# A change to a kernel

A Trainium2 kernel in raw Bass. Each change is traced through the code before it is run; then its result is given, and at the end why.

## The inputs

The reference program's inputs, by name, type and shape:

~~~text
x: float32 [128, 64, 384]
adj: float32 [128, 64, 64]
L0_gnn_W_left: float32 [2, 384, 384]
L0_gnn_W_right: float32 [2, 384, 384]
L0_gnn_W_lin: float32 [2, 384, 384]
L0_gnn_b_lin: float32 [2, 384]
L0_gnn_ln_a: float32 [2, 384]
L0_gnn_ln_b: float32 [2, 384]
L1_gnn_Wl: float32 [2, 384, 384]
L1_gnn_bl: float32 [2, 384]
L1_gnn_Ws: float32 [2, 384, 384]
L1_gnn_bs: float32 [2, 384]
L1_gnn_Wr: float32 [2, 384, 384]
L1_gnn_br: float32 [2, 384]
L1_gnn_ln_w: float32 [2, 384]
L1_gnn_ln_b: float32 [2, 384]
~~~

## The kernel

This version passes the check below. Parts that the changes do not touch are left out, as marked.

~~~python
from contextlib import ExitStack
import numpy as np
import concourse.bass as bass
from concourse import mybir
ALU = mybir.AluOpType
ACT = mybir.ActivationFunctionType
AX = mybir.AxisListType
F32 = mybir.dt.float32
F32R = mybir.dt.float32r
BF16 = mybir.dt.bfloat16
P = 128
NT = 4
# ... lines 13 to 15 left out
RING = 4
# ... lines 17 to 27 left out
def nth(i, unit, per, k):
    return i * (UNITS * per) + (unit * per + k + 1)
# ... lines 30 to 33 left out
class Shared:
    def __init__(self, nc, ctx, H, layers):
        self.H = H
        self.KO = KO = H // P
        self.HC = H + 2
        def sb(name, shape, dt=F32):
            return ctx.enter_context(nc.sbuf_tensor("b_" + name, shape, dt))
# ... lines 41 to 46 left out
        self.z = [sb(f"z{s}", [P, NT, self.HC]) for s in range(STREAMS)]
        self.bias = sb("bias", [P, 3, layers, H])
# ... lines 49 to 54 left out
        self.turn = [ctx.enter_context(nc.psum_tensor(f"b_turn{n}", [P, 512], F32)) for n in range(2)]
        self.work = [ctx.enter_context(nc.psum_tensor(f"b_work{n}", [P, 512], F32)) for n in range(RING)]
        self.score_ps = ctx.enter_context(nc.psum_tensor("b_score_ps", [P, NT, 2, P], F32))
        self.stored = [ctx.enter_context(nc.semaphore(f"b_stored{s}")) for s in range(STREAMS)]
        self.turned, self.turn_read, self.ht_ready, self.score_full = (
            ctx.enter_context(nc.semaphore("b_" + n)) for n in ("turned", "turn_read", "ht_ready", "score_full"))
        self.eye_ready, self.part_set = (ctx.enter_context(nc.semaphore("b_" + n)) for n in ("eye_ready", "part_set"))
        self.folded, self.next_split, self.next_small, self.bank_free = (
            ctx.enter_context(nc.semaphore("b_" + n)) for n in ("folded", "next_split", "next_small", "bank_free"))
# ... lines 64 to 67 left out
def symmetric_scores(pe, sh, s):
    ht, score_ps = sh.ht[s], sh.score_ps
    for t in range(NT):
        tile = slice(t * P, (t + 1) * P)
        for k in range(sh.KO):
            mm = pe.matmul(score_ps[:, t, :, :], ht[:, k, 0, tile], ht[:, k, :, tile],
                           start=(t % 2 == 0 and k == 0), stop=False, skip_group_check=True)
    mm.then_inc(sh.score_full, 1)
def gated_layers(nc, ctx, sh, x, x_t, adj, adj_t, w_left, w_right, w_lin_t, b_lin, ln_a, ln_b, table, x1,
                 next_w, next_b, next_ln_w, next_ln_b):
    H, KO, HC = sh.H, sh.KO, sh.HC
# ... lines 79 to 81 left out
    LAYERS = w_left.shape[0]
# ... lines 83 to 86 left out
    QB, VB = 2 * KO, NT
    WN = QB + 2 * NT
    assert LAYERS == 2 and WN * UNITS % RING == 0 and UNITS * KO % 2 == 0
# ... lines 90 to 94 left out
    with ExitStack() as overlaid:
        def late(name, shape, dt=F32):
            return ctx.enter_context(nc.sbuf_tensor("g_" + name, shape, dt))
        def sb(name, shape, dt=F32):
            return overlaid.enter_context(nc.sbuf_tensor("g_" + name, shape, dt))
        def sem(name):
            return ctx.enter_context(nc.semaphore("g_" + name))
# ... lines 102 to 121 left out
        bias = sb("bias", [P, LAYERS, H])
# ... lines 123 to 127 left out
        v_full = sb("v_full", [P, NT, H])
# ... lines 129 to 133 left out
        work = sh.work
# ... lines 135 to 138 left out
        V0 = KO * 2 * TOK - NT * HC
        assert V0 >= 2 * TOK
        v_hi = qv_hi[:, V0:].rearrange("p (t h) -> p t h", t=NT)
        v_lo = qv_lo[:, V0:].rearrange("p (t h) -> p t h", t=NT)
        stage = [b[:, 0:KO, 0:H] for b in (v_full, z[0], z[1], x_res[0], x_res[1], z[0])]
# ... lines 144 to 156 left out
        work_full, work_free = sem("work_full"), sem("work_free")
        q_hi_ready, score_full, masked, score_ready = sem("q_hi_ready"), sem("score_full"), sem("masked"), sem("score_ready")
        exp_ready, prob_ready, prob_hi_ready, prob_lo_ready = sem("exp_ready"), sem("prob_ready"), sem("prob_hi_ready"), sem("prob_lo_ready")
        v_hi_ready, v_lo_ready, ones_set = sem("v_hi_ready"), sem("v_lo_ready"), sem("ones_set")
# ... lines 161 to 166 left out
        def query_use(unit, j):
            return unit * WN + (0 if j == 0 else NT + j)
        def value_use(unit, t):
            return unit * WN + NT + QB + t
        def context_use(unit, t):
            return (unit + 1) * WN + 1 + t
        def layer_of(unit):
            return unit % UNITS // STREAMS
        def used(i, use):
            return i * (UNITS * WN) + (use + 1)
        def sync_program(sp):
# ... lines 178 to 184 left out
            def small_loads():
                sp.wait_ge(cleared, 4)
                load_adj(0, 0)
                sp.dma_start(bias[:], b_lin.partition_broadcast(P)).then_inc(bias_in, 16)
# ... lines 189 to 238 left out
            def next_tables():
                for m in range(3):
                    sp.dma_start(sh.bias[:, m], next_b[m].partition_broadcast(P)).then_inc(next_small, 16)
# ... lines 242 to 257 left out
        def tensor_program(pe):
            def turn_block(i, unit, k):
# ... lines 260 to 262 left out
                bank = turn[(s * KO + k) % 2]
                for t in range(NT):
                    mm = pe.transpose(bank[:, t * P:(t + 1) * P], z[s][:, t, k * P:(k + 1) * P], eye)
                mm.then_inc(turned, 1)
            def work_bank(i, use):
                wait(pe, work_free, used(i, use - RING))
                return work[use % RING]
            def query(i, unit, j):
# ... lines 271 to 274 left out
                bank = work_bank(i, query_use(unit, j))
                pairs = [(w[:, layer, d, k, m * P:(m + 1) * P], h[s][:, k, :])
                         for k in range(KO) for w, h in three_products(w_hi, w_lo, ht_hi, ht_lo)]
                for n, (w, h) in enumerate(pairs):
                    mm = pe.matmul(bank[:], w, h, start=(n == 0), stop=(n == len(pairs) - 1))
                return mm
            def scores(i, unit, turn_next):
                s = unit % STREAMS
                pe.wait_ge(work_free, used(i, query_use(unit, QB - 1)))
                wait(pe, score_ready, nth(i, unit, 1, -1))
                for t in range(NT):
                    if t == NT // 2 and turn_next:
                        turn_block(i, unit + 1, 2)
                    pairs = [(h[s][:, m, t * P:(t + 1) * P], q[:, m, t, :, :])
                             for m in range(KO) for h, q in three_products(ht_hi, ht_lo, q_hi, q_lo)]
                    for n, (h, q) in enumerate(pairs):
                        mm = pe.matmul(score_ps[:, t, :, :], h, q, start=(n == 0), stop=(n == len(pairs) - 1))
                mm.then_inc(score_full, 1)
            def value(i, unit, t, uses=1):
                layer, s = divmod(unit % UNITS, STREAMS)
                pe.wait_ge((first_split, second_split)[layer], 3)
                bank = work_bank(i, value_use(unit, t))
                pairs = [(h[s][:, k, t * P:(t + 1) * P], w[:, layer, 2, k, :])
                         for k in range(KO) for h, w in three_products(ht_hi, ht_lo, w_hi, w_lo)]
                for n, (h, w) in enumerate(pairs):
                    mm = pe.matmul(bank[:, 0:H], h, w, start=(n == 0), stop=(n == len(pairs) - 1))
                mm.then_inc(work_full, uses)
            def contexts(i, unit):
                pe.wait_ge(prob_lo_ready, nth(i, unit, 1, 0))
                pe.wait_ge(ones_set, nth(i, unit, 1, 0))
                for t in range(NT):
                    pe.wait_ge(v_lo_ready, nth(i, unit, NT, t))
                    bank = work_bank(i, context_use(unit, t))
                    for n, (p, v) in enumerate(three_products(prob_hi, prob_lo, v_hi, v_lo)):
                        mm = pe.matmul(bank[:, 0:HC], p[:, t, :], v[:, t, :], start=(n == 0), stop=(n == 2))
                    mm.then_inc(work_full, 1)
            def next_turn(k):
# ... lines 312 to 316 left out
                for t in range(NT):
                    mm = pe.transpose(turn[k % 2][:, t * P:(t + 1) * P], x_in[0][:, t, k * P:(k + 1) * P], eye)
                mm.then_inc(sh.turned, 1)
# ... lines 320 to 323 left out
            def one_pass(i, last):
                for unit in range(UNITS):
# ... lines 326 to 334 left out
                    if more:
                        query(i, unit + 1, 0).then_inc(work_full, 1)
# ... lines 337 to 339 left out
                    if more:
                        for j in range(1, QB):
                            query(i, unit + 1, j).then_inc(work_full, 1)
# ... lines 343 to 349 left out
            query(0, 0, 0).then_inc(work_full, 1 + NT)
            for j in range(1, QB):
                query(0, 0, j).then_inc(work_full, 1)
# ... lines 353 to 357 left out
        def scalar_program(act):
            def weight_hi(n):
                act.wait_ge(stage_in[n], 16)
                nc.scalar.activation(weight_halves[n][0], stage[n], ACT.Copy).then_inc(upper_split, 1)
            def next_weight_hi(n):
                act.wait_ge(next_stage_in[n], 16)
                last_use = value_use(1, NT - 1) if n == 2 else query_use(1, QB - 1)
                act.wait_ge(work_full, used(PASSES - 1, last_use))
                nc.scalar.activation(w_hi[:, 0, n], next_stage[n % 2][:], ACT.Copy).then_inc(next_upper, 1)
            def next_turn_out(k):
                act.wait_ge(sh.turned, k + 1)
                nc.scalar.activation(ht_hi[0][:, k, :], turn[k % 2][:], ACT.Copy).then_inc(sh.turn_read, 1)
            def turn_out(i, unit, k):
                layer, s = divmod(unit % UNITS, STREAMS)
                if layer == 0:
                    act.wait_ge(x_loaded[s], 16 * (i + unit // UNITS + 1))
                    nc.scalar.activation(ht_hi[s][:, k, :], xt_in[s][:, k, :], ACT.Copy).then_inc(turn_read, 1)
                else:
                    act.wait_ge(turned, (i * STREAMS + s) * KO + k + 1)
                    for out in (ht_full[:, k, :], ht_hi[s][:, k, :]):
                        op = nc.scalar.activation(out, turn[(s * KO + k) % 2][:], ACT.Relu,
                                                  bias=shift_f[:, k:k + 1], scale=gain_f[:, k:k + 1])
                    op.then_inc(turn_read, 1)
            def query_hi(i, unit, j):
                d, m = divmod(j, KO)
                use = query_use(unit, j)
                act.wait_ge(work_full, used(i, use))
                nc.scalar.activation(q_hi[:, m, :, d, :], work[use % RING][:], ACT.Copy).then_inc(q_hi_ready, 1)
# ... lines 386 to 388 left out
            def probabilities_hi(i, unit):
                act.wait_ge(prob_ready, nth(i, unit, 1, 0))
                nc.scalar.activation(prob_hi[:], prob[:], ACT.Copy).then_inc(prob_hi_ready, 1)
            def value_hi(i, unit, t):
                act.wait_ge(work_free, used(i, value_use(unit, t)))
                nc.scalar.activation(v_hi[:, t, 0:H], v_full[:, t, :], ACT.Copy).then_inc(v_hi_ready, 1)
            def contexts_out(i, unit):
# ... lines 396 to 398 left out
                for t in range(NT):
                    use = context_use(unit, t)
                    act.wait_ge(work_full, used(i, use))
                    nc.scalar.activation(z[s][:, t, :], work[use % RING][:, 0:HC], ACT.Copy).then_inc(ctx_ready, 1)
            def final_normalise(i, s, tiles=NT):
                act.wait_ge(foffset_ready, i * STREAMS + s + 1)
                for t in range(tiles):
                    nc.scalar.activation(z[s][:, t, 0:H], z[s][:, t, 0:H], ACT.Identity, scale=frstd[s][:, t:t + 1],
                                         bias=foffset[s][:, t:t + 1]).then_inc(x1_ready, 1)
            def normalise(i, s):
                act.wait_ge(offset_ready, i * STREAMS + s + 1)
                for t in range(NT):
                    nc.scalar.activation(z[s][:, t, 0:H], z[s][:, t, 0:H], ACT.Identity, scale=rstd[:, t:t + 1],
                                         bias=offset[:, t:t + 1]).then_inc(z_ready, 1)
            def up_to_contexts(i, unit, last):
                more = not (last and unit == UNITS - 1)
                if more and layer_of(unit + 1) == 1:
# ... lines 416 to 421 left out
                value_hi(i, unit, 0)
                value_hi(i, unit, 1)
                probabilities_hi(i, unit)
                value_hi(i, unit, 2)
                if not more:
                    next_turn_out(2)
                value_hi(i, unit, 3)
# ... lines 429 to 431 left out
            def one_pass(i, last):
                for unit in range(UNITS):
# ... lines 434 to 441 left out
                    if more:
                        for j in range(3, QB):
                            query_hi(i, unit + 1, j)
                            if not last and layer_of(unit + 2) == 0:
# ... lines 446 to 454 left out
            weight_hi(0)
            weight_hi(1)
            weight_hi(2)
            query_hi(0, 0, 0)
            for j in range(1, QB):
                query_hi(0, 0, j)
                if j < 4:
                    weight_hi(j + 2)
# ... lines 463 to 467 left out
            nc.scalar.activation(sh.eye_r[:], eye, ACT.Copy).then_inc(sh.eye_ready, 1)
# ... lines 469 to 476 left out
        def gpsimd_program(pool):
            def weight_lo(n):
                pool.wait_ge(upper_split, n + 1)
                hi, lo = weight_halves[n]
                nc.gpsimd.tensor_tensor(lo, stage[n], hi.bitcast(F32), ALU.subtract).then_inc(second_split, 1)
            def x_lo(i, unit):
                s = unit % UNITS
                for k in range(KO):
                    pool.wait_ge(turn_read, nth(i, unit, KO, k))
                    nc.gpsimd.tensor_tensor(ht_lo[s][:, k, :], xt_in[s][:, k, :], ht_hi[s][:, k, :].bitcast(F32),
                                            ALU.subtract).then_inc(x_split, 1)
            def next_weight_lo(n):
                pool.wait_ge(next_upper, n + 1)
                for k in range(KO):
                    op = nc.gpsimd.tensor_tensor(w_lo[:, 0, n, k], next_stage[n % 2][:, k],
                                                 w_hi[:, 0, n, k].bitcast(F32), ALU.subtract)
# ... lines 493 to 498 left out
            def value_lo(i, unit, t):
                pool.wait_ge(v_hi_ready, nth(i, unit, NT, t))
                nc.gpsimd.tensor_tensor(v_lo[:, t, 0:H], v_full[:, t, :], v_hi[:, t, 0:H].bitcast(F32),
                                        ALU.subtract).then_inc(v_lo_ready, 1)
                if t == 0:
                    nc.gpsimd.memset(v_hi[:, :, H:HC].bitcast(F32), 1.0)
                    nc.gpsimd.memset(v_lo[:, :, H:HC].bitcast(F32), 0.0).then_inc(ones_set, 1)
# ... lines 506 to 511 left out
            def one_pass(i, last):
                for unit in range(UNITS):
# ... lines 514 to 519 left out
                    if not last and layer_of(unit + 2) == 0:
# ... lines 521 to 539 left out
            nc.gpsimd.memset(powers[:, 1, 0:2], -0.5).then_inc(work_free, NT)
# ... lines 541 to 559 left out
        def vector_program(dve):
            def weight_lo(n):
                dve.wait_ge(upper_split, n + 1)
                hi, lo = weight_halves[n]
                nc.vector.tensor_tensor(lo, stage[n], hi.bitcast(F32), ALU.subtract).then_inc(first_split, 1)
            def first_x_lo(k):
                dve.wait_ge(turn_read, k + 1)
                nc.vector.tensor_tensor(ht_lo[0][:, k, :], xt_in[0][:, k, :], ht_hi[0][:, k, :].bitcast(F32),
                                        ALU.subtract).then_inc(x_split, 1)
            def turn_lo(i, unit, k):
                s = unit - STREAMS
                dve.wait_ge(turn_read, nth(i, unit, KO, k))
                nc.vector.tensor_tensor(ht_lo[s][:, k, :], ht_full[:, k, :], ht_hi[s][:, k, :].bitcast(F32),
                                        ALU.subtract).then_inc(ht_ready, 1)
            def next_turn_lo(k):
                dve.wait_ge(sh.turn_read, k + 1)
                nc.vector.tensor_tensor(ht_lo[0][:, k, :], turn[k % 2][:], ht_hi[0][:, k, :].bitcast(F32),
                                        ALU.subtract).then_inc(sh.ht_ready, 1)
            def query_lo(i, unit, j):
                d, m = divmod(j, KO)
                dve.wait_ge(q_hi_ready, nth(i, unit, QB, j))
                bank = work[query_use(unit, j) % RING][:].rearrange("p (t i) -> p t i", t=NT)
                op = nc.vector.tensor_tensor(q_lo[:, m, :, d, :], bank, q_hi[:, m, :, d, :].bitcast(F32),
                                             ALU.subtract)
                op.then_inc(work_free, 1)
            def mask_scores(i, unit):
# ... lines 586 to 592 left out
                nc.vector.tensor_tensor(score_l[:], score_l[:], score_r[:], ALU.add).then_inc(score_ready, 1)
            def probabilities(i, unit):
                s = unit % STREAMS
                dve.wait_ge(exp_ready, nth(i, unit, 1, 0))
                nc.vector.tensor_tensor(prob[:], prob[:], a_tr[s][:], ALU.mult).then_inc(prob_ready, 1)
            def probabilities_lo(i, unit):
                dve.wait_ge(prob_hi_ready, nth(i, unit, 1, 0))
                nc.vector.tensor_tensor(prob_lo[:], prob[:], prob_hi[:].bitcast(F32), ALU.subtract)\
                    .then_inc(prob_lo_ready, 1)
            def biased_value(i, unit, t, uses=1):
                layer = unit % UNITS // STREAMS
                use = value_use(unit, t)
                dve.wait_ge(work_full, used(i, use))
                nc.vector.tensor_tensor(v_full[:, t, :], work[use % RING][:, 0:H],
                                        bias[:, layer, :], ALU.add).then_inc(work_free, uses)
            def context_stats(i, unit, t, more=True):
                dve.wait_ge(ctx_ready, nth(i, unit, NT, t))
                nc.vector.bn_stats(stats[:, t, :], work[context_use(unit, t) % RING][:, 0:H])\
                    .then_inc(work_free if more else sh.bank_free, 1)
            def variances(i, unit, more=True):
                layer, s = divmod(unit, STREAMS)
                if more:
                    dve.wait_ge(work_free, used(i, context_use(unit, NT - 1)))
                else:
                    dve.wait_ge(sh.bank_free, NT)
                nc.vector.tensor_scalar(denom[:], z[s][:, :, H], 1e-10, EPS, ALU.add, ALU.mult)
# ... lines 619 to 624 left out
            def deviations(i, unit):
                layer = unit // STREAMS
                dve.wait_ge(sigma_ready, nth(i, unit, 1, 0))
                nc.vector.tensor_tensor(denom[:], denom[:], sigma[:], ALU.add).then_inc(denom_ready, 1)
# ... lines 629 to 634 left out
            def gain_and_shift(i, s, t):
                nc.vector.scalar_tensor_tensor(z[s][:, t, 0:H], z[s][:, t, 0:H], mv[:, t, 0:1], gain[:],
                                               ALU.subtract, ALU.mult).then_inc(gained, 1)
                dve.wait_ge(gained, i * (STREAMS * NT) + s * NT + t + 1)
                nc.vector.scalar_tensor_tensor(z[s][:, t, 0:H], z[s][:, t, 0:H], rstd[:, t:t + 1], shift[:],
                                               ALU.mult, ALU.add).then_inc(scaled, 1)
            def add_residual(i, s, tiles=range(NT)):
                dve.wait_ge(res_loaded[s], 16 * (i + 1))
                for t in tiles:
                    dve.wait_ge(scaled, i * (STREAMS * NT) + s * NT + t + 1)
                    nc.vector.scalar_tensor_tensor(z[s][:, t, 0:H], z[s][:, t, 0:H], 0.0, x_res[s][:, t, :],
                                                   ALU.max, ALU.add).then_inc(summed, 1)
# ... lines 647 to 649 left out
            def final_var(i, s):
# ... lines 651 to 656 left out
                nc.vector.tensor_tensor(fvar[:], fvar[:], fmv[:, :, 1], ALU.add).then_inc(fvar_ready, 1)
# ... lines 658 to 661 left out
            def one_pass(i, last):
                for unit in range(UNITS):
                    more = not (last and unit == UNITS - 1)
                    layer, s = divmod(unit, STREAMS)
                    if more:
                        variances(i, unit)
                        deviations(i, unit)
                        for j in range(1, QB):
                            query_lo(i, unit + 1, j)
                            if layer == 1 and j in (2, 3):
                                gain_and_shift(i, s, j - 2)
                        if layer == 1:
                            gain_and_shift(i, s, 2)
                            gain_and_shift(i, s, 3)
                        up_to_contexts(i, unit + 1, last, s if layer == 1 else None)
            def up_to_contexts(i, unit, last, s):
                more = not (last and unit == UNITS - 1)
                turn_next = more and layer_of(unit + 1) == 1
# ... lines 680 to 692 left out
                probabilities(i, unit)
# ... lines 694 to 697 left out
                probabilities_lo(i, unit)
# ... lines 699 to 728 left out
            class Tail:
# ... lines 730 to 736 left out
                def gain_and_shift(t):
                    gain_and_shift(*end, t)
# ... lines 739 to 751 left out
def softmax_layers(nc, ctx, sh, gated, x1, adj_t, w_nbr_t, table, out):
    H, KO, HC = sh.H, sh.KO, sh.HC
    const, w_hi, w_lo, x_in, a_tr = sh.const, sh.w_hi, sh.w_lo, sh.x_in, sh.a_tr
    bias, gain_f, shift_f, gain, shift = sh.bias, sh.gain_f, sh.shift_f, sh.gain, sh.shift
# ... lines 756 to 759 left out
    eye_r, part = sh.eye_r, sh.part
    LAYERS = w_nbr_t[0].shape[0]
    PASSES = x1.shape[0] // (TOK * STREAMS)
    SCALE = float(H) ** -0.5
    SIDES = 3
# ... lines 765 to 771 stand in the diff
    out_v = out.rearrange("a n h -> (a n) h").rearrange("(i s t p) h -> i s p t h", s=STREAMS, t=NT, p=P)
    adj_t_v = adj_t.rearrange("(i s t b) r c -> i s b r t c", s=STREAMS, t=NT, b=2)
    gated_sync, gated_tensor, gated_scalar, gated_gpsimd, gated_vector = gated
    with ExitStack() as block_ctx:
        def sb(name, shape, dt=F32):
            return ctx.enter_context(nc.sbuf_tensor("s_" + name, shape, dt))
        def sem(name):
            return ctx.enter_context(nc.semaphore("s_" + name))
        keep = [[sb(f"keep{s}{n}", [P, NT, P]) for n in range(3)] for s in range(STREAMS)]
# ... lines 781 to 787 stand in the diff
        prob_lo = [sb(f"prob_lo{n}", [P, NT, P], F32R) for n in range(2)]
        power = sb("power", [P, NT])
        row_max = sb("row_max", [P, NT])
        exp_bias = sb("exp_bias", [P, NT])
        exp_sum = [sb(f"exp_sum{n}", [P, NT]) for n in range(2)]
# ... lines 793 to 804 left out
        FIRST = 1
        work = sh.work[FIRST:] + sh.work[:FIRST]
# ... lines 807 to 811 left out
        stage_in = [sem(f"stage_in{n}") for n in range(SIDES)]
        upper_split, split = sem("upper_split"), sem("split")
        x_copied = [sem(f"x_copied{s}") for s in range(STREAMS)]
        power_set = sem("power_set")
        keep_ready = [sem(f"keep_ready{s}") for s in range(STREAMS)]
        work_full, work_free = sem("work_full"), sh.bank_free
        part_copied, folded = sem("part_copied"), sh.folded
        max_ready, bias_ready, sums_ready = sem("max_ready"), sem("bias_ready"), sem("sums_ready")
# ... lines 820 to 826 stand in the diff
        offset_ready, foffset_ready = sem("offset_ready"), sem("foffset_ready")
        normed, gained, scaled, summed, fstats_ready = sem("normed"), sem("gained"), sem("scaled"), sem("summed"), sem("fstats_ready")
        fmean_ready, fvar_ready, frstd_ready, out_ready = sem("fmean_ready"), sem("fvar_ready"), sem("frstd_ready"), sem("out_ready")
        last_ready, own_gained, own_scaled = sem("last_ready"), sem("own_gained"), sem("own_scaled")
        def value_job(j):
            return divmod(j, SIDES)
        before = [16 * (PASSES + 1) for _ in range(STREAMS)]
        def freed(i, unit, j):
            return nth(i, unit, WN, j) + RING
        def layer_of(unit):
            return unit % UNITS // STREAMS
# ... lines 838 to 842 left out
        def _(sp):
# ... lines 844 to 859 left out
            sp.wait_ge(split, SIDES)
# ... lines 861 to 889 left out
        def _(pe):
            gated_tensor(pe)
            def turn_block(i, unit, k):
# ... lines 893 to 902 left out
                bank = turn[(unit * KO + k) % 2]
                for t in range(NT):
                    mm = pe.transpose(bank[:, t * P:(t + 1) * P], src[:, t, k * P:(k + 1) * P], eye)
                mm.then_inc(turned, 1)
            def work_bank(i, unit, j):
                pe.wait_ge(work_free, freed(i, unit, j - RING))
                return work[(unit * WN + j) % RING]
# ... lines 910 to 913 left out
            def fold_parts(i, unit):
                pe.wait_ge(part_copied, nth(i, unit, 1, 0))
                for bank in (0, 2):
                    pe.matmul(score_ps[:, bank:bank + 2, 0, :], eye_r[:], part[:, bank:bank + 2, :],
                              start=False, stop=False, skip_group_check=True)
                for t in range(NT):
                    mm = pe.matmul(score_ps[:, t, 0, :], part[:, t, :], eye_r[:], start=False,
                                   stop=(t == NT - 1), skip_group_check=True)
                mm.then_inc(folded, 1)
            def turn_exponentials(i, unit):
                pe.wait_ge(sums_ready, nth(i, unit, 1, 0))
                for t in range(NT):
                    mm = pe.transpose(turn[0][:, t * P:(t + 1) * P], expo[:, t, :], eye)
                mm.then_inc(exp_turned, 1)
            def values(i, unit, j):
                layer, s = divmod(unit, STREAMS)
# ... lines 930 to 945 stand in the diff
                    for n, (p, v) in enumerate(pairs):
                        mm = pe.matmul(bank[:, 0:HC], p, v, start=(n == 0), stop=(n == len(pairs) - 1))
                    mm.then_inc(work_full, 1)
            def one_pass(i, last):
                for unit in range(UNITS):
# ... lines 951 to 954 left out
                    if layer_of(unit) == 1:
# ... lines 956 to 970 left out
            pe.wait_ge(sh.next_split, SIDES)
# ... lines 972 to 975 left out
        def _(act):
            gated_contexts_out, gated_normalise = gated_scalar(act)
            def weight_hi(n):
                act.wait_ge(stage_in[n], 16)
                nc.scalar.activation(w_hi[:, 1, n], stage[n], ACT.Copy).then_inc(upper_split, 1)
            def turn_out(i, unit, k):
                layer, s = divmod(unit % UNITS, STREAMS)
                act.wait_ge(turned, nth(i, unit, KO, k))
                bank = turn[(unit * KO + k) % 2]
                if layer == 0:
                    nc.scalar.activation(ht_hi[s][:, k, :], bank[:], ACT.Copy).then_inc(turn_read, 1)
                else:
                    for out_ in (ht_hi[s][:, k, :], bank[:]):
                        op = nc.scalar.activation(out_, bank[:], ACT.Relu, bias=shift_f[:, k:k + 1],
                                                  scale=gain_f[:, k:k + 1])
                    op.then_inc(turn_read, 1)
            def copy_part(i, unit):
                act.wait_ge(score_full, nth(i, unit, 1, 0))
                for b in range(2):
                    h = slice(b * HALF, (b + 1) * HALF)
                    op = nc.scalar.activation(part[h, :, h], score_ps[h, :, 1, h], ACT.Copy)
                op.then_inc(part_copied, 1)
            def exponentials(i, unit):
                if layer_of(unit) == 0:
# ... lines 1000 to 1004 left out
                for t in range(NT):
                    shifted = dict(bias=exp_bias[:, t:t + 1]) if layer_of(unit) == 1 else {}
                    op = nc.scalar.activation(expo[:, t, :], score_ps[:, t, 0, :], ACT.Exp, scale=SCALE,
                                              accum_out=exp_sum[unit % 2][:, t:t + 1], **shifted)
                op.then_inc(sums_ready, 1)
            def probabilities_hi(i, unit):
# ... lines 1011 to 1021 stand in the diff
                    nc.scalar.activation(z[s][:, t, 0:H], z[s][:, t, 0:H], ACT.Identity, scale=frstd[s][:, t:t + 1],
                                         bias=foffset[s][:, t:t + 1]).then_inc(out_ready, 1)
            def normalise(i, unit, more):
                layer, s = divmod(unit, STREAMS)
                act.wait_ge(offset_ready, nth(i, unit, 1, 0))
                for t in range(NT if layer == 0 or more else LAST_GT):
# ... lines 1028 to 1045 stand in the diff
                    copy_part(i, unit + 1)
            def one_pass(i, last, first=False):
                for unit in range(UNITS):
                    more = not (last and unit == UNITS - 1)
                    if more:
                        first_half(i, unit + 1)
                    normalise(i, unit, more)
                    if more:
                        second_half(i, unit + 1, not (last and unit == UNITS - 2), first and unit == 0)
                    if unit >= STREAMS:
                        final_normalise(i, unit - STREAMS, tiles=NT if more else NT // 2)
            act.wait_ge(sh.part_set, 1)
# ... lines 1058 to 1073 stand in the diff
            with act.Fori(1, PASSES - 1) as i:
                one_pass(i, False)
            one_pass(PASSES - 1, True)
        @block.gpsimd
        def _(pool):
            gated_roots, gated_final_roots = gated_gpsimd(pool)
            def weight_lo(n):
                pool.wait_ge(upper_split, n + 1)
                for k in range(KO):
                    op = nc.gpsimd.tensor_tensor(w_lo[:, 1, n, k], stage[n][:, k], w_hi[:, 1, n, k].bitcast(F32),
                                                 ALU.subtract)
                op.then_inc(split, 1)
            def masks(i, s, first=False):
                pool.wait_ge(adj_loaded[s], 32 * (i + 1))
                if not first:
                    pool.wait_ge(own_ready, nth(i, 2 + s - UNITS, 1, 0))
# ... lines 1090 to 1100 stand in the diff
                    pool.wait_ge(keep_ready[s], i + unit // UNITS + 1)
                    pool.wait_ge(sums_ready, nth(i, unit, 1, 0))
                else:
                    pool.wait_ge(exp_turned, in_layer(i, unit))
                nc.gpsimd.tensor_tensor(expo[:], expo[:], keep[s][2][:], ALU.mult).then_inc(diag_ready, 1)
# ... lines 1106 to 1111 left out
            def gain_and_shift(i, s, t):
                done = i * (STREAMS * NT) + s * NT + t + 1
                pool.wait_ge(normed, done)
                nc.gpsimd.tensor_tensor(z[s][:, t, 0:H], z[s][:, t, 0:H], gain[:], ALU.mult).then_inc(gained, 1)
                pool.wait_ge(gained, done)
                nc.gpsimd.tensor_tensor(z[s][:, t, 0:H], z[s][:, t, 0:H], shift[:], ALU.add).then_inc(scaled, 1)
            def one_pass(i, last, first=False):
                for unit in range(UNITS):
# ... lines 1120 to 1141 stand in the diff
                        final_roots(i, s)
                    if not last and unit % STREAMS == 1:
                        masks(i + 1, unit // STREAMS)
            pool.wait_ge(sh.next_split, SIDES)
            masks(0, 0, first=True)
            gated_final_roots(0)
            gated_roots()
            pool.wait_ge(folded, 1)
            pool.wait_ge(sh.next_small, 16 * 7)
            nc.gpsimd.memset(v_hi[:, :, :, H:HC].bitcast(F32), 1.0)
# ... lines 1152 to 1164 stand in the diff
                one_pass(i, False)
            one_pass(PASSES - 1, True)
        @block.vector
        def _(dve):
            gated = gated_vector(dve)
            def turn_lo(i, unit, k):
                s = unit % STREAMS
                dve.wait_ge(turn_read, nth(i, unit, KO, k))
                nc.vector.tensor_tensor(ht_lo[s][:, k, :], turn[(unit * KO + k) % 2][:],
                                        ht_hi[s][:, k, :].bitcast(F32), ALU.subtract).then_inc(ht_ready, 1)
            def maximum(i, unit):
                done = in_layer(i, unit)
                dve.wait_ge(folded, nth(i, unit, 1, 0))
                nc.vector.tensor_reduce(row_max[:], score_ps[:, :, 0, :], AX.X, ALU.max).then_inc(max_ready, 1)
                dve.wait_ge(max_ready, done)
                nc.vector.tensor_scalar(exp_bias[:], row_max[:], -SCALE, None, ALU.mult).then_inc(bias_ready, 1)
# ... lines 1181 to 1195 stand in the diff
                    dve.wait_ge(keep_ready[s], i + unit // UNITS + 1)
                    dve.wait_ge(exp_ready, in_layer(i, unit))
                else:
                    dve.wait_ge(exp_turned, in_layer(i, unit))
                for n in range(2):
                    nc.vector.tensor_tensor(side_prob[n], raw[0], keep[s][n][:], ALU.mult).then_inc(prob_ready, 1)
            def probabilities_lo(i, unit):
                for n in range(2):
                    dve.wait_ge(prob_hi_ready, nth(i, unit, 2, n))
                    nc.vector.tensor_tensor(prob_lo[n][:], side_prob[n], prob_hi[n][:].bitcast(F32), ALU.subtract)\
                        .then_inc(prob_lo_ready, 1)
            def own_probability(i, unit):
                dve.wait_ge(diag_ready, nth(i, unit, 1, 0))
                nc.vector.tensor_reduce(own[:], expo[:], AX.X, ALU.add).then_inc(own_ready, 1)
            def contexts_out(i, unit):
# ... lines 1211 to 1214 left out
                for t in range(NT):
                    j = VB + t
                    bank = work[(unit * WN + j) % RING]
                    dve.wait_ge(work_full, nth(i, unit, WN, j))
                    nc.vector.scalar_tensor_tensor(z[s][:, t, 0:H + 1], v_own[:, t, :], own[:, t:t + 1],
                                                   bank[:, 0:H + 1], ALU.mult, ALU.add).then_inc(work_free, 1)
                    dve.wait_ge(work_free, freed(i, unit, j))
                    nc.vector.bn_stats(stats[:, t, :], z[s][:, t, 0:H]).then_inc(stats_ready, 1)
            def variances(i, unit):
                layer, s = divmod(unit, STREAMS)
                dve.wait_ge(stats_ready, nth(i, unit, NT, NT - 1))
                nc.vector.scalar_tensor_tensor(total[:], exp_sum[unit % 2][:], 1e-10, z[s][:, :, H], ALU.mult,
                                               ALU.add).then_inc(total_begun, 1)
# ... lines 1228 to 1235 left out
                nc.vector.tensor_tensor(var[:], mv[:, :, 1], total[:], ALU.add).then_inc(var_ready, 1)
# ... lines 1237 to 1240 left out
            def last_gain_and_shift(s):
                for t in range(LAST_GT, NT):
                    nc.vector.scalar_tensor_tensor(z[s][:, t, 0:H], z[s][:, t, 0:H], mv[:, t, 0:1], gain[:],
                                                   ALU.subtract, ALU.mult).then_inc(own_gained, 1)
                for t in range(LAST_GT, NT):
                    dve.wait_ge(own_gained, t - LAST_GT + 1)
                    nc.vector.scalar_tensor_tensor(z[s][:, t, 0:H], z[s][:, t, 0:H], rstd[:, t:t + 1], shift[:],
                                                   ALU.mult, ALU.add).then_inc(own_scaled, 1)
            def add_residual(i, s, tiles, by_pool=NT):
                dve.wait_ge(x_copied[s], 16 * (i + 1))
                for t in tiles:
# ... lines 1252 to 1255 left out
                    nc.vector.scalar_tensor_tensor(z[s][:, t, 0:H], z[s][:, t, 0:H], 0.0, x_res[s][:, t, :],
                                                   ALU.max, ALU.add).then_inc(summed, 1)
# ... lines 1258 to 1261 left out
            def final_var(i, s):
# ... lines 1263 to 1268 left out
                nc.vector.tensor_tensor(fvar[:], fvar[:], fmv[:, :, 1], ALU.add).then_inc(fvar_ready, 1)
# ... lines 1270 to 1272 left out
                    .then_inc(foffset_ready, 1)
            def final_normalise(i, s):
                dve.wait_ge(foffset_ready, i * STREAMS + s + 1)
                for t in range(NT // 2, NT):
                    nc.vector.tensor_scalar(z[s][:, t, 0:H], z[s][:, t, 0:H], frstd[s][:, t:t + 1], foffset[s][:, t:t + 1],
# ... lines 1278 to 1288 stand in the diff
                    turn_lo(i, unit + 1, 0)
                    turn_lo(i, unit + 1, 1)
                biased_value(i, unit, 9)
                if more:
                    turn_lo(i, unit + 1, 2)
# ... lines 1294 to 1305 left out
            def one_pass(i, last, first=False):
                for unit in range(UNITS):
                    layer, s = divmod(unit, STREAMS)
                    variances(i, unit)
                    if not (last and unit == UNITS - 1):
                        if layer_of(unit + 1) == 1:
                            maximum(i, unit + 1)
                        for j in range(SIDES):
                            biased_value(i, unit + 1, j)
                            if first and unit == 0 and j == 0:
# ... lines 1316 to 1318 left out
                        if first and unit == 0:
                            gated.final_offset()
                        up_to_contexts(i, unit + 1, last, s if layer == 1 else None)
                    else:
                        deviations(i, unit)
                        last_gain_and_shift(s)
                        add_residual(i, s, range(NT), LAST_GT)
# ... lines 1326 to 1330 left out
            probabilities(0, 0)
            dve.wait_ge(sh.next_small, 16 * 7)
            biased_value(0, 0, 0)
            gated.deviations()
            probabilities_lo(0, 0)
            biased_value(0, 0, 1)
            gated.gain_and_shift(0)
            biased_value(0, 0, 2)
            gated.gain_and_shift(1)
            nc.vector.memset(v_own[:, :, H:H + 1], 1.0)
            biased_value(0, 0, 3)
            gated.gain_and_shift(2)
            biased_value(0, 0, 4)
            gated.gain_and_shift(3)
            biased_value(0, 0, 5)
            biased_value(0, 0, 6)
            gated.residual_and_stats((0,))
# ... lines 1348 to 1359 left out
            one_pass(0, False, first=True)
# ... lines 1361 to 1364 left out
    B, S, H = x.shape
# ... lines 1366 to 1396 left out
~~~

## The check

Each version is built for the chip and then run in the instruction-level simulator with its race detector on. The run must end, and the outputs must be finite and agree with the reference within bounds. A version can fail by a data race, a semaphore race, a deadlock, NaN or inf, wrong values, a read of memory that it has not written, or a refusal by the build. The simulator fills memory that was never written with NaN and refuses most reads of bytes that still belong to an earlier tile.

## Change 1, to the kernel above

~~~diff
--- before.py
+++ after.py
@@ -765,7 +765,6 @@
     VB = NT * SIDES
     WN = VB + NT
     LAST_GT = 1
-    VF = 4
     HALF = P // 2
     assert LAYERS == 2 and WN * UNITS % RING == 0 and UNITS * KO % 2 == 0
     x_v = x1.rearrange("(i s t p) h -> i s p t h", s=STREAMS, t=NT, p=P)
@@ -781,7 +780,6 @@
         x_res = [sb(f"x_res{s}", [P, NT, H]) for s in range(STREAMS)]
         v_hi = sb("v_hi", [P, NT, 2, HC], F32R)
         v_lo = sb("v_lo", [P, NT, 2, HC], F32R)
-        v_full = sb("v_full", [P, VF, H])
         v_own = sb("v_own", [P, NT, H + 1])
         expo = sb("expo", [P, NT, P])
         prob_hi = [sb(f"prob_hi{n}", [P, NT, P], F32R) for n in range(2)]
@@ -820,7 +818,7 @@
         exp_ready, exp_turned = sem("exp_ready"), sem("exp_turned")
         prob_ready, prob_hi_ready, prob_lo_ready = sem("prob_ready"), sem("prob_hi_ready"), sem("prob_lo_ready")
         diag_ready, own_ready = sem("diag_ready"), sem("own_ready")
-        v_hi_ready, v_lo_ready = sem("v_hi_ready"), sem("v_lo_ready")
+        v_hi_ready, seeded = sem("v_hi_ready"), sem("seeded")
         stats_ready, mean_ready, total_begun, total_ready, var_ready, rstd_ready, z_ready = (
             sem("stats_ready"), sem("mean_ready"), sem("total_begun"), sem("total_ready"), sem("var_ready"),
             sem("rstd_ready"), sem("z_ready"))
@@ -930,16 +928,21 @@
                 t, side = value_job(j)
                 if layer == 1:
                     pe.wait_ge(split, side + 1)
-                bank = work_bank(i, unit, j)
+                if side < 2:
+                    pe.wait_ge(seeded, nth(i, unit, 2 * NT, 2 * t + side))
+                    bank = work[(unit * WN + j) % RING]
+                else:
+                    bank = work_bank(i, unit, j)
                 pairs = [(h[s][:, k, t * P:(t + 1) * P], w[:, layer, side, k, :])
                          for k in range(KO) for h, w in three_products(ht_hi, ht_lo, w_hi, w_lo)]
                 for n, (h, w) in enumerate(pairs):
-                    mm = pe.matmul(bank[:, 0:H], h, w, start=(n == 0), stop=(n == len(pairs) - 1))
+                    mm = pe.matmul(bank[:, 0:H], h, w, start=(n == 0 and side == 2), stop=(n == len(pairs) - 1),
+                                   skip_group_check=True)
                 mm.then_inc(work_full, 1)
             def contexts(i, unit):
                 pe.wait_ge(prob_lo_ready, nth(i, unit, 2, 1))
                 for t in range(NT):
-                    pe.wait_ge(v_lo_ready, nth(i, unit, 2 * NT, 2 * t + 1))
+                    pe.wait_ge(work_free, freed(i, unit, t * SIDES + 1))
                     bank = work_bank(i, unit, VB + t)
                     pairs = [(p[n][:, t, :], v[:, t, n, :])
                              for n in range(2) for p, v in three_products(prob_hi, prob_lo, v_hi, v_lo)]
@@ -1011,11 +1014,16 @@
                 for n in range(2):
                     act.wait_ge(prob_ready, nth(i, unit, 2, n))
                     nc.scalar.activation(prob_hi[n][:], side_prob[n], ACT.Copy).then_inc(prob_hi_ready, 1)
-            def values_hi(i, unit, t):
-                for n in range(2):
-                    act.wait_ge(work_free, freed(i, unit, t * SIDES + n))
-                    nc.scalar.activation(v_hi[:, t, n, 0:H], v_full[:, (2 * t + n) % VF, :], ACT.Copy)\
-                        .then_inc(v_hi_ready, 1)
+            def seed(i, unit, j):
+                t, side = value_job(j)
+                act.wait_ge(work_free, freed(i, unit, j - RING))
+                nc.scalar.activation(work[(unit * WN + j) % RING][:, 0:H], bias[:, side, layer_of(unit), :], ACT.Copy)\
+                    .then_inc(seeded, 1)
+            def value_hi(i, unit, j):
+                t, side = value_job(j)
+                act.wait_ge(work_full, nth(i, unit, WN, j))
+                nc.scalar.activation(v_hi[:, t, side, 0:H], work[(unit * WN + j) % RING][:, 0:H], ACT.Copy)\
+                    .then_inc(v_hi_ready, 1)
             def final_normalise(i, s, tiles=NT):
                 act.wait_ge(foffset_ready, i * STREAMS + s + 1)
                 for t in range(tiles):
@@ -1028,18 +1036,30 @@
                     nc.scalar.activation(z[s][:, t, 0:H], z[s][:, t, 0:H], ACT.Identity, scale=rstd[:, t:t + 1],
                                          bias=offset[:, t:t + 1]).then_inc((z_ready, normed)[layer], 1)
             def first_half(i, unit):
+                seed(i, unit, 0)
+                seed(i, unit, 1)
                 exponentials(i, unit)
-                values_hi(i, unit, 0)
+                seed(i, unit, 3)
+                value_hi(i, unit, 0)
+                value_hi(i, unit, 1)
+                seed(i, unit, 4)
+                seed(i, unit, 6)
             def second_half(i, unit, more, tail):
-                values_hi(i, unit, 1)
+                value_hi(i, unit, 3)
+                value_hi(i, unit, 4)
+                seed(i, unit, 7)
                 probabilities_hi(i, unit)
                 if tail:
                     gated_normalise(1)
-                values_hi(i, unit, 2)
+                value_hi(i, unit, 6)
+                seed(i, unit, 9)
+                value_hi(i, unit, 7)
+                seed(i, unit, 10)
                 if more:
                     for k in range(KO):
                         turn_out(i, unit + 1, k)
-                values_hi(i, unit, 3)
+                value_hi(i, unit, 9)
+                value_hi(i, unit, 10)
                 if tail:
                     weight_hi(2)
                 if more:
@@ -1058,16 +1078,28 @@
             act.wait_ge(sh.next_small, 16 * 7)
             copy_part(0, 0)
             gated_contexts_out()
+            seed(0, 0, 0)
+            seed(0, 0, 1)
             exponentials(0, 0)
+            seed(0, 0, 3)
             probabilities_hi(0, 0)
+            value_hi(0, 0, 0)
+            value_hi(0, 0, 1)
+            seed(0, 0, 4)
+            seed(0, 0, 6)
             gated_normalise(0)
-            for t in range(3):
-                values_hi(0, 0, t)
-                if t == 1:
-                    weight_hi(0)
+            value_hi(0, 0, 3)
+            value_hi(0, 0, 4)
+            seed(0, 0, 7)
+            weight_hi(0)
+            value_hi(0, 0, 6)
+            seed(0, 0, 9)
+            value_hi(0, 0, 7)
+            seed(0, 0, 10)
             for k in range(KO):
                 turn_out(0, 1, k)
-            values_hi(0, 0, 3)
+            value_hi(0, 0, 9)
+            value_hi(0, 0, 10)
             copy_part(0, 1)
             weight_hi(1)
             one_pass(0, False, first=True)
@@ -1090,11 +1122,6 @@
                 for n, c in enumerate((C_LT, C_GT, C_EYE)):
                     op = nc.gpsimd.tensor_tensor(keep[s][n][:], a_tr[s][:], over_tiles(c), ALU.mult)
                 op.then_inc(keep_ready[s], 1)
-            def values_lo(i, unit, t):
-                for n in range(2):
-                    pool.wait_ge(v_hi_ready, nth(i, unit, 2 * NT, 2 * t + n))
-                    nc.gpsimd.tensor_tensor(v_lo[:, t, n, 0:H], v_full[:, (2 * t + n) % VF, :],
-                                            v_hi[:, t, n, 0:H].bitcast(F32), ALU.subtract).then_inc(v_lo_ready, 1)
             def diagonal(i, unit):
                 s = unit % STREAMS
                 if layer_of(unit) == 0:
@@ -1120,22 +1147,13 @@
                     layer, s = divmod(unit, STREAMS)
                     more = not (last and unit == UNITS - 1)
                     roots(i, unit)
-                    if more:
-                        values_lo(i, unit + 1, 0)
                     if first and unit == 0:
                         gated_final_roots(1)
                     if layer == 1:
-                        for t in range(NT // 2 if more else LAST_GT):
+                        for t in range(NT if more else LAST_GT):
                             gain_and_shift(i, s, t)
                     if more:
-                        values_lo(i, unit + 1, 1)
                         diagonal(i, unit + 1)
-                    if layer == 1 and more:
-                        for t in range(NT // 2, NT):
-                            gain_and_shift(i, s, t)
-                    if more:
-                        values_lo(i, unit + 1, 2)
-                        values_lo(i, unit + 1, 3)
                     if first and unit == 0:
                         weight_lo(2)
                     if layer == 1:
@@ -1152,13 +1170,9 @@
             nc.gpsimd.memset(v_lo[:, :, :, H:HC].bitcast(F32), 0.0)
             nc.gpsimd.memset(power[:], -0.5).then_inc(power_set, 1)
             pool.wait_ge(power_set, 1)
-            values_lo(0, 0, 0)
-            values_lo(0, 0, 1)
             diagonal(0, 0)
+            masks(0, 1, first=True)
             weight_lo(0)
-            values_lo(0, 0, 2)
-            masks(0, 1, first=True)
-            values_lo(0, 0, 3)
             weight_lo(1)
             one_pass(0, False, first=True)
             with pool.Fori(1, PASSES - 1) as i:
@@ -1181,15 +1195,15 @@
             def biased_value(i, unit, j):
                 layer = layer_of(unit)
                 t, side = value_job(j)
-                dve.wait_ge(work_full, nth(i, unit, WN, j))
+                bank = work[(unit * WN + j) % RING]
                 if side < 2:
-                    if 2 * t >= VF:
-                        dve.wait_ge(v_lo_ready, nth(i, unit, 2 * NT, 2 * t + side - VF))
-                    dst = v_full[:, (2 * t + side) % VF, :]
+                    dve.wait_ge(v_hi_ready, nth(i, unit, 2 * NT, 2 * t + side))
+                    nc.vector.tensor_tensor(v_lo[:, t, side, 0:H], bank[:, 0:H], v_hi[:, t, side, 0:H].bitcast(F32),
+                                            ALU.subtract).then_inc(work_free, 1)
                 else:
-                    dst = v_own[:, t, 0:H]
-                nc.vector.tensor_tensor(dst, work[(unit * WN + j) % RING][:, 0:H], bias[:, side, layer, :],
-                                        ALU.add).then_inc(work_free, 1)
+                    dve.wait_ge(work_full, nth(i, unit, WN, j))
+                    nc.vector.tensor_tensor(v_own[:, t, 0:H], bank[:, 0:H], bias[:, side, layer, :], ALU.add)\
+                        .then_inc(work_free, 1)
             def probabilities(i, unit):
                 s = unit % STREAMS
                 if layer_of(unit) == 0:
@@ -1278,11 +1292,11 @@
                                             ALU.mult, ALU.add).then_inc(last_ready, 1)
             def up_to_contexts(i, unit, last, s):
                 more = not (last and unit == UNITS - 1)
+                probabilities(i, unit)
                 for j in range(3, 6):
                     biased_value(i, unit, j)
-                probabilities(i, unit)
+                probabilities_lo(i, unit)
                 biased_value(i, unit, 6)
-                probabilities_lo(i, unit)
                 biased_value(i, unit, 7)
                 biased_value(i, unit, 8)
                 if more:
~~~

### Trace

**Step 1. The hunks in order.**
- `VF` and `v_full` go; so does the use of `v_lo_ready`, and `seeded` is new.
- `values`: sides 0 and 1 wait on `seeded`, take the bank without `work_bank`, and never pass `start`. Side 2 keeps `work_bank` and its `start`; all sides now pass `skip_group_check=True`.
- `contexts`: the wait on `v_lo_ready` becomes a wait on `work_free`.
- Scalar: `seed` writes the bias into a work bank, and `value_hi` copies the bank to `v_hi`. Both are spread over `first_half`, `second_half` and the prologue.
- GpSimd: `values_lo` goes, `gain_and_shift` runs all tiles before `diagonal`, and `masks(0, 1)` moves before `weight_lo(0)`.
- Vector: `biased_value` now writes `v_lo` for sides 0 and 1; `probabilities` and `probabilities_lo` move earlier.

**Step 2. Does a non-`start` matmul add onto a scalar-written seed?** The Trainium skill's PSUM page says scalar writes leave the written bits alone, and that a matmul without `first_mm` adds only where the bit is set. Job 0 of unit 0 uses `work[0]`, which is `sh.work[1]`. Its last user was a gated context with `start=(n == 0)` over columns 0:HC on 128 partitions, so bits 0:H are set after it. Later users are side-2 jobs (0:H, start), contexts (0:HC, start) and seeded jobs, which clear nothing. Each start matmul sets the bits of the columns it writes, so bits 0:H stay set throughout. The seed is added once. The write is fp32 into PSUM by the scalar engine, which is legal. `bias` is covered by `act.wait_ge(sh.next_small, 16 * 7)`, issued before the first seed.

**Step 3. Bank and count arithmetic.** WN = 12 + 4 = 16 and RING = 4. `freed(0,0,-4)` = 1, so seeds 0, 1 and 3 wait for 1, 2 and 4, which the gated context statistics supply. Seed 4 waits for 5 (job 0 freed), seed 6 for 7, seed 7 for 8, seed 9 for 10 and seed 10 for 11. Seeds are issued in the order 0,1,3,4,6,7,9,10, and PE waits `nth(…, 2*t+side)` in the same order: 1 to 8. For unit 4 of a pass, 4·16 mod 4 = 0 and `layer_of(4)` = 0, so the wrap agrees. Only the vector engine adds to `work_free` in this block, in job order.

**Step 4. Bank conflicts inside one job.** Seed waits for the release, PE waits for `seeded`, `value_hi` waits for `work_full`, and the vector subtraction waits for `v_hi_ready` before it reads and releases the bank. Each pair of engines on one bank is ordered by these four waits.

**Step 5. Does the prologue stop?** Seed 4 needs biased 0, which needs `value_hi` 0, issued just before it. Seed 6 needs biased 2, which needs biased 1 (`value_hi` 1 done) and PE job 2 (`work_free` 3). Between them stands `probabilities_lo(0, 0)`, whose `prob_hi_ready` was issued earlier. Seed 7 needs biased 3 (`value_hi` 3 done). Seed 9 needs biased 5, seed 10 biased 6 after `value_hi` 6. None waits for a later scalar instruction. PE job 11 needs biased 7, whose `value_hi` 7 is also earlier. Then `turn_out` 0 to 2 run before `value_hi` 9; `turn_lo` 0 and 1 precede biased 9 in the printed `up_to_contexts`. The prologue's corresponding vector lines are left out.

**Step 6. A middle trip.** For unit+1, `first_half` needs contexts 0, 1 and 3 of the previous unit and biased 0 to 2, which do not wait for `normalise`. Seed 7 needs biased 3, now behind `probabilities`, which in layer 1 needs `exp_turned`. PE must therefore issue `turn_exponentials` before job 7. The lines that place it are left out. The early position of `if layer_of(unit) == 1:` makes that plausible, not proven. In the last pass, the last unit skips the `more` work, and the GpSimd gains stop at `LAST_GT` as before.

**Step 7. Reuse of `v_hi` and `v_lo` between units.** `value_hi(i, unit+1, 0)` waits for `work_full` of a job that follows all the contexts of the old unit on PE. Matmuls complete in program order, as the TensorE page states, so those reads are over. The `v_lo` write follows through `v_hi_ready`.

**Step 8. What did the removed `v_lo_ready` wait cover besides columns 0:H?** `contexts` reads `v[:, t, n, :]`, all HC columns, with H:HC included. Those come from GpSimd:
`nc.gpsimd.memset(v_hi[:, :, :, H:HC].bitcast(F32), 1.0)` and
`nc.gpsimd.memset(v_lo[:, :, :, H:HC].bitcast(F32), 0.0)`.
Neither has an increment. The next memset raises `power_set`, and its only printed wait is on the pool itself. Previously `values_lo` followed that wait on the same engine and raised `v_lo_ready`, for which PE waited. That gave PE a signal from GpSimd issued after the memsets.

**Step 9. Is another chain left for unit 0?** PE `contexts(0, 0)` waits for three things:
- `prob_lo_ready`: vector, from scalar `prob_hi`, from vector `probabilities(0, 0)`, from `keep_ready[0]` and `exp_ready`. `keep_ready[0]` comes from `masks(0, 0, first=True)`, which the pool issues before the memsets.
- `work_free` at `freed(0,0,1)` = 6, and the bank wait `freed(0,0,8)` = 13: vector, from `v_hi_ready` and `work_full`. These are scalar and PE only.
- For `gated.deviations()`, ahead of biased 1, the pool part is `gated_roots()`, also before the memsets.

Besides `power_set`, the signals of Pool's prologue after the memsets are `diag_ready` from `diagonal(0, 0)`, `keep_ready[1]` and `split`. The first feeds `own_probability`, which `contexts_out` needs, not the PE contexts. The second feeds `probabilities(0, 1)`, behind `contexts_out(0, 0)`. `split` is waited for by PE in layer 1. A left-out vector line that puts `own_probability(0, 0)` before biased 8 would create an order; in the printed `up_to_contexts` nothing like it stands before biased 9.

So the first context matmul reads columns H:HC with nothing ordering it after the memsets. In time the memsets likely land well earlier, so the values would probably be right; the missing order remains for a race detector.

**Step 10. The remaining places.** The `masks(0, 1)` move reads `a_tr[1]` after `adj_loaded`; whether SP's load or `stage` overlays depend on `weight_lo(0)` is in left-out lines. The GpSimd gains before `diagonal` wait for `normed`, which needs `offset_ready` and the `first_half` issued before `normalise` on the scalar engine; that half does not wait for the `diagonal` behind the gains. No cycle shows there.

**Step 11. Weighing.** The seed arithmetic, written bits and bank order hold on the printed lines. The ones and zeros columns of `v_hi` and `v_lo` lost their only visible order towards PE when `v_lo_ready` went. That is present on every schedule and met at the first contexts. A deadlock over `turn_exponentials` is a lesser possibility. The forecast is a data race between the GpSimd memsets and the context matmuls of unit 0.

Verdict before the run: it fails with a data race (chance of passing: 24 in 100).

### Result

The version failed with a data race.

~~~text
RaceCondition: Single-core race (core 0)
READ(s_v_hi) without proper synchronization with prior op WRITE(s_v_hi) which is Pool instruction #346, but this READ is only synchronized with Pool instructions through #345.
Prior Instruction I-5467 :  PL Memset wait:S[b_next_small]>=112 out=[dt.float32@s_v_hi_set+384:[[3088, 128], [386, 8], [1, 2]]] mode=Const constant=1065353216 
Current Instruction I-2265 :  PE Matmult wait:S[b_bank_free]>=R[PE_tmp_2262] out=[dt.float32@b_work1_set:[[512, 128], [1, 386]]] in=[dt.float32r@s_v_hi_set:[[3088, 128], [1, 386]], dt.float32r@s_prob_hi0_set:[[512, 128], [1, 128]]] start_tensor_calc=True stop_tensor_calc=False tile_size=(128, 128) tile_position=(0, 0) 
~~~

## Trying a fix

Steps 8 and 9 found it: Pool #346, I-5467, sets columns H:HC of s_v_hi; PE's I-2265 reads 386 columns, ordered only through #345. PE needs a signal after both memsets. `power_set` is raised by the next Pool memset, over all 128 partitions, and covers v_lo too.

~~~diff
--- before.py
+++ after.py
@@ -941,4 +941,5 @@
                 mm.then_inc(work_full, 1)
             def contexts(i, unit):
+                pe.wait_ge(power_set, 1)
                 pe.wait_ge(prob_lo_ready, nth(i, unit, 2, 1))
                 for t in range(NT):
~~~

The third memset follows both constant-column memsets on Pool, so its increment orders every later context read after them. The printed code raises `power_set` once, and Pool reaches it before any instruction that needs these contexts, so no cycle appears. Remaining risks are a later fault hidden by this early stop, such as the moved `masks(0, 1)` or the position of `turn_exponentials` in left-out lines. Passing is likely. Chance of passing: 77 in 100.

The patched version passed the check.

The pass confirms that a wait on `power_set` gives PE the missing order for the first contexts; the patched version was not run on a chip. The patch cures the fault and keeps the whole change. The first contexts now also wait for the memset of `power`, which they do not read. An increment on the `v_lo` memset, waited for by PE, would serve too, as `ones_set` does in the gated block.

## Why change 1 failed

The rule, in the Trainium skill's architecture page, is that engines run in parallel and are ordered only by semaphores. Before the change, Pool ran the memsets, then `pool.wait_ge(power_set, 1)`, then `values_lo`, and PE waited for the `v_lo_ready` that this raised. A chip has no order here either and could read stale columns (not run).

The trace in hindsight. Steps 8 and 9 decided it: the removed wait had also covered columns H:HC, and no remaining printed chain leads from Pool after the memsets to PE before its first context matmul. Recounted: 6 and 13 for the two `work_free` waits hold, as do the seed waits 1, 2, 4, 5, 7, 8, 10 and 11.

Steps 5, 6 and 10 rested partly on left-out lines: the prologue's turn work, the place of `turn_exponentials`, and the `a_tr` and stage loads. The patched version keeps all of that order, so its pass settles them for the simulator. It also keeps the seeds and the matmuls without `start`, so step 2's sum agreed there.

To carry over. When a producer moves to another engine and its semaphore wait is removed, list every earlier write on the old engine that the wait also ordered, such as one-time memsets of columns the producer itself never wrote.
